# A change to a kernel

A Trainium2 kernel in raw Bass for eight cores. Each change is traced through the code before it is run; then its result is given, and at the end why.

## The inputs

From the reference program:

~~~python
kernel_name = 'mk_hybrid_d1_jaxref_1024_317c5b'
~~~

The reference program's inputs, by name, type and shape, before any split over the cores:

~~~text
L0_attn_a_x: float32 [8, 2048, 1024]
L0_attn_a_q_proj_weight: float32 [1024, 1024]
L0_attn_a_k_proj_weight: float32 [1024, 1024]
L0_attn_a_v_proj_weight: float32 [1024, 1024]
L0_attn_a_o_proj_weight: float32 [1024, 1024]
L0_attn_b_Wq: float32 [1024, 1024]
L0_attn_b_Wv: float32 [1024, 1024]
L0_attn_b_Wg: float32 [1024, 1024]
L0_attn_b_Wo: float32 [1024, 1024]
L0_attn_b_beta: float32 [16]
L0_attn_b_ln_gamma: float32 [1024]
L0_attn_b_ln_beta: float32 [1024]
L0_ffn_gw1: float32 [256, 1024]
L0_ffn_gb1: float32 [256]
L0_ffn_gw2: float32 [8, 256]
L0_ffn_gb2: float32 [8]
L0_ffn_qWm: float32 [1024, 1024]
L0_ffn_qU: float32 [8, 1024, 16]
L0_ffn_qS: float32 [8, 16]
L0_ffn_qV: float32 [8, 16, 1024]
L0_ffn_qb: float32 [1024]
L0_ffn_kWm: float32 [1024, 1024]
L0_ffn_kU: float32 [8, 1024, 16]
L0_ffn_kS: float32 [8, 16]
L0_ffn_kV: float32 [8, 16, 1024]
L0_ffn_kb: float32 [1024]
L0_ffn_vWm: float32 [1024, 1024]
L0_ffn_vU: float32 [8, 1024, 16]
L0_ffn_vS: float32 [8, 16]
L0_ffn_vV: float32 [8, 16, 1024]
L0_ffn_vb: float32 [1024]
L0_ffn_oWm: float32 [1024, 1024]
L0_ffn_oU: float32 [8, 1024, 16]
L0_ffn_oS: float32 [8, 16]
L0_ffn_oV: float32 [8, 16, 1024]
L0_ffn_ob: float32 [1024]
~~~

## The kernel

This version passes the check below. Parts that the changes do not touch are left out, as marked.

~~~python
import numpy as np
import ml_dtypes
import concourse.bass as bass
import concourse.mybir as mybir
from concourse.bass_utils import run_bass_kernel_spmd
F32 = mybir.dt.float32
BF16 = mybir.dt.bfloat16
AF = mybir.ActivationFunctionType
ALU = mybir.AluOpType
AX = mybir.AxisListType
D = 1024
T = 2048
ND = 8
NT = 16
NP = 8
DH = 64
CH = 512
QU = 256
EPS = 1e-5
ASCALE = float(DH) ** -0.5
NRING = 6
NLN = 4
VP = 132
PG = 67
FFN = ("f1", "f2")
PREV = {"a": "x", "f1": "a", "b": "f1", "f2": "b"}
# ... lines 27 to 31 left out
PVBANKS = (6,)
# ... lines 33 to 42 left out
NXO = {"x": 4, "a": 4, "f1": 4, "b": 4, "f2": 4}
UBASE = {"a": 0, "f1": 64, "b": 128, "f2": 192}
TLAT, CLAT = 5.0, 3.0
C_MM = 0.2165
C_MMH = 0.11
C_SWITCH = 0.096
VBY = (0, 2, 4, 6)
# ... lines 50 to 55 stand in the diff
LATE = -2
WARM_FROM = 4.0
C_PV = 0.245
LAT = {"DMA": 0.0, "PE": 0.12, "ACT": 0.1, "DVE": 0.08, "POOL": 0.1, "SP": 0.05}
def sets_of(L):
# ... lines 61 to 73 left out
def ev(*key):
    return ("e",) + key
class Job:
    def __init__(self, key, eng, dur, prio, pre):
        self.key, self.eng, self.dur, self.prio = key, eng, dur, prio
# ... lines 79 to 82 left out
        self.key, self.n, self.each, self.prio = key, n, each, prio
# ... lines 84 to 88 left out
        self.bank = None
class Plan:
# ... lines 91 to 93 left out
        self.order = {e: [] for e in ("PE", "ACT", "DVE", "POOL", "SP", "DMA")}
# ... lines 95 to 98 left out
    def job(self, key, eng, dur, prio, pre=(), nbytes=0):
        assert key not in self.jobs, key
        j = Job(key, eng, dur, prio, [x for x in pre if x is not None])
        j.nbytes = nbytes
        self.jobs[key] = j
    def group(self, key, n, prio, pre, eng, dur, epre=(), each=C_MM, step=1, hold=()):
# ... lines 105 to 109 left out
    def run(self):
# ... lines 111 to 156 left out
            return tiles[si]["L"] if si == 0 or si < nS and tiles[si]["L"] == tiles[si - 1]["L"] else tiles[si - 1]["L"]
# ... lines 158 to 178 left out
                if si == 0 or tiles[si - 1]["L"] == t["L"] or ("E", si - 1) in done:
# ... lines 180 to 182 left out
                same = si + 1 < nS and tiles[si + 1]["L"] == tiles[si]["L"]
# ... lines 184 to 256 left out
        def usable(g):
# ... lines 258 to 264 left out
            if g.key[0] == "V" and g.hold and not all(k in done for k in g.hold):
                idle = [b for b in allb if bank_busy[b] is None]
                prv = PREV[g.key[1]]
# ... lines 268 to 315 left out
                    att = False
        self.time = now
def on_dma(key):
    if key[0] == "T":
        return key[1] in DMA_T and DMA_T[key[1]] <= key[2] < 12
# ... lines 321 to 326 stand in the diff
        return (L == "x" and key[2] < 4) or (L in ("a", "f1") and key[2] >= LASTROW) or L == "b"
    if k == "V":
        return L == "a" and key[2] < 4
    if k == "XV":
        return True
    return False
def build_plan():
    P = Plan()
    job, group = P.job, P.group
# ... lines 336 to 338 left out
    for L in ("a", "f1", "f2"):
# ... lines 340 to 349 left out
    P.units = units
    P.uidx = uidx
# ... lines 352 to 355 left out
    P.utile = {}
    for u, (L, p, c) in enumerate(units):
        n = c + 1 if L == "a" else 8
        for m in range(n):
# ... lines 360 to 378 left out
            if m == n - 1:
                job(("ue", u), "DVE", 0.72, -2000,
                    [("PV", i)] + ([("C", "", u - 2)] if u >= 2 else []))
                if on_dma(("C", "", u)):
                    job(("C", "", u), "SP", 0.08, -500, [("ue", u)], 65536)
                    job(ev("C", "", u), "DMA", 0, 0, [("C", "", u)])
                    continue
                group(("C", "", u), 2, -500 + pos[(L, p, c)] * 1e-3, [("ue", u)], "DVE", 0.3, each=0.055)
    def ctx_ready(L, t):
        return [ev("C", "", uidx[(L, p, t // 2)]) for p in range(NP)]
# ... lines 389 to 396 stand in the diff
            job(("T", L, t), "SP", 0.08, prio, [("ln2", L, t)], 262144)
            job(ev("T", L, t), "DMA", 0, prio, [("T", L, t)])
            return
        e = where(("T", L, t))
        group(("T", L, t), ND, prio, [("ln2", L, t)], e, 1.02 if e == "ACT" else 0.7, each=0.055, step=8)
    for t in range(NT):
        due = pos[("a", 0, t // 2)] - 0.4 + 0.01 * (t % 2)
        job(("xl", "x", t), "SP", 0.08, due, [("Q", "a", 4, 0)] if 8 <= t < 12 else [("ln2", "x", t - 4)] if t >= 12 else [ev("T", "x", 3)] if t >= 4 else [], 524288)
        norm("x", t, due, [("xl", "x", t)])
    sqn = [0]
    P.sqslot, P.sqbefore = {}, {}
# ... lines 408 to 421 left out
        if L in FFN:
# ... lines 423 to 437 left out
    L = "a"
# ... lines 439 to 465 left out
        for key in vkeys(L, t):
# ... lines 467 to 471 left out
    def out_proj(L, due, free0, w, dst_first=()):
        nx = NXO[L]
# ... lines 474 to 504 left out
    for L in FFN:
        B = UBASE[L]
        prv = PREV[L]
# ... lines 508 to 528 left out
        for j in range(2):
            job(("wv", L, j), "POOL", 1.2, B - 3 + j, wvfree[j], 2097152)
        job(("gl", L), "SP", 0.08, B - 2.5, kt_lo, 1048576)
        job(("vd", L), "POOL", 1.2, B - 2.8, kt_hi, 524288)
        job(("vb", L), "SP", 0.08, B - 2.2, kt_hi, 524288)
        for x in "kq":
            job(("lvt" + x, L), "POOL", 1.2, B - 2.7, misc_free, 524288)
        job(("lvto", L), "POOL", 1.2, B - 1.7, misc_free + xnm_free, 524288)
# ... lines 537 to 551 stand in the diff
            for key in vkeys(L, t):
                q = key[3]
                w = vwidth(L, t, q)
                group(key, ND + 1, (B - 0.9 if q == 0 else pos[(L, VBY[q], 0)] - VJ) + 0.01 * t,
                      [ev("T", prv, t), ("wv", L, q // 2)], "DVE", 0.7 if w == CH else 0.42,
                      epre=[("vb", L)] + vfree, hold=[ev("XV", L, t // 4), ("luv", L)],
# ... lines 558 to 568 left out
        for it in items:
            kind, p = it
# ... lines 571 to 614 left out
        for p in range(NP):
            for s in range(2):
                guard(L, "K", p, s, pos[(L, p, 0)] - (KD if p else GLATE))
                guard(L, "Q", p, s, pos[(L, p, 4 * s)] - (QD if p or s else GLATE))
                neg(L, p, s, 0)
        job(("obl", L), "SP", 0.08, B + 40, allx, 524288)
        weo = [ev("EO", L, b, j) for b in range(ND) for j in range(2)]
# ... lines 622 to 627 stand in the diff
    job(("bw", "q"), "POOL", 1.2, B - 8, [lastu("f1", p) for p in range(4)], 4194304)
    job(("bw", "g"), "POOL", 1.2, B - 7, [lastu("f1", 7)], 4194304)
    job(("wo", "b"), "POOL", 1.2, B - 10, [k for t in range(NT) for k in vkeys("f1", t)], 4194304)
    att_end = lastu("f1", 7)
    for c in range(4):
        b0 = B + 8 * c
# ... lines 634 to 674 left out
    def wait_ge(self, sem, v):
        if v and v > self.seen.get(sem.name, 0):
            self.seen[sem.name] = v
            self.e.wait_ge(sem, v)
def build_program():
    nc = bass.Bass("TRN2", target_bir_lowering=False)
    P = build_plan()
# ... lines 682 to 713 left out
    def sb(name, shape, dt):
        return nc.alloc_sbuf_tensor(name, shape, dt)
    XA = sb("XA", [128, 16384], BF16)
    XB = sb("XB", [128, 16384], BF16)
    KT = sb("KT", [128, 16384], BF16)
# ... lines 719 to 724 left out
    WOT = {"a": W2, "f1": W2, "b": W1, "f2": W1}
    IDENTB = sb("IDENTBs", [128, 128], BF16)
    ONES = sb("ONESs", [128, 128], BF16)
    TRI = sb("TRIs", [128, 128], BF16)
    SELP = sb("SELPs", [128, 8], F32)
    CST = sb("CST", [128, 54], F32)
    FBQ, FBK = CST[:, 0:8], CST[:, 8:16]
# ... lines 732 to 739 stand in the diff
    CAR = sb("CAR", [128, 8], F32)
    SM = sb("SM", [128, 96], F32)
    NEGC = sb("NEGC", [128, 64], F32)
    KMX = sb("KMX", [128, 64], F32)
    RC = sb("RC", [128, 8], F32)
    PRT = sb("PRT", [128, 128], F32)
    LNS = sb("LNS", [128, 16 * NLN], F32)
    STT = [LNS[:, 16 * i:16 * i + 12] for i in range(NLN)]
    MV = [LNS[:, 16 * i + 12:16 * i + 14] for i in range(NLN)]
    RSD = [LNS[:, 16 * i + 14:16 * i + 16] for i in range(NLN)]
    MISC = sb("MISC", [128, 22 * 1024], BF16)
# ... lines 751 to 753 left out
    WK = [mi(6), mi(7)]
    WQ = [mi(8), mi(9)]
    RAW = [mi(10, 2).bitcast(F32), mi(12, 2).bitcast(F32)]
    LVT = {"k": mi(14), "q": mi(15), "o": mi(18)}
    LU = {"k": mi(16), "q": mi(17), "o": mi(19)}
    SQ = [MISC[:, 20480 + i * 512:20480 + (i + 1) * 512] for i in range(3)]
# ... lines 760 to 766 stand in the diff
    XVV = KT[:, 14336:16384]
    YB = [[MISC[:, i * 4096 + d * 512:i * 4096 + (d + 1) * 512] for d in range(ND)] for i in range(2)]
    YQ = [MISC[:, 8192 + d * 512:8192 + (d + 1) * 512] for d in range(ND)]
    ST = [mi(12 + i).bitcast(F32) for i in range(2)]
    BM = [mi(14 + i).bitcast(F32) for i in range(3)]
# ... lines 772 to 777 left out
    BK = [PSD[i // 2][:, (i % 2) * 512:(i % 2) * 512 + 512] for i in range(6)] + [PSX[0][:], PSX[1][:]]
    GB = BK[PVBANKS[0]]
    ZW = GB
    GA = GB[:, 256:512]
# ... lines 782 to 791 left out
    def xo(L, t):
        s_ = t % NXO[L]
        if L == "x":
            if 4 <= t < 8:
                return KT[:, 8192 + 2048 * s_:8192 + 2048 * (s_ + 1)].bitcast(F32)
            return mi(10 + 2 * s_, 2).bitcast(F32)
        return ARE[ARENA[L][0]][:, s_ * 2048:(s_ + 1) * 2048].bitcast(F32)
    def xn(L, t):
        if L in ("x", "a"):
            return mi(18 + t % 2)
        if L == "b":
            return mi(19 + t % 2)
        o = 8192 + (t % 2) * 1024
        return ARE[ARENA[L][0]][:, o:o + 1024]
# ... lines 806 to 820 left out
    n = {}
    def number(keys):
        for i, k in enumerate(keys):
            n[k] = i + 1
    pe = P.order["PE"]
# ... lines 826 to 837 stand in the diff
    def landed(keys):
        for i, k in enumerate(keys):
            nd[k] = 16 * (i + 1)
    for s_ in range(4):
        landed([k for k in P.order["SP"] if k[0] == "xl" and k[1] == "x" and k[2] % 8 == s_])
        landed([k for k in P.order["SP"] if k[0] == "xl" and k[1] == "x" and k[2] % 8 == s_ + 4])
        landed([k for k in P.order["SP"] if k[0] == "xl" and k[1] != "x" and k[2] % NXO[k[1]] == s_])
# ... lines 845 to 853 left out
        nd[k] = 16 * (i // 2 + 1)
    for i, L in enumerate(("a", "f1", "f2")):
        for j in range(2):
            nd[("wv", L, j)] = 16 * (i + 1)
    for i, L in enumerate(FFN):
        for k in ("gl", "vd", "vb", "lvtk", "lvtq", "lvto", "ruv", "ruk", "ruq", "obl"):
            nd[(k, L)] = 16 * (i + 1)
    sem = nc.alloc_semaphore
    tF, tS, tP, tG = sem("t_group"), sem("t_score"), sem("t_pv"), sem("t_gate")
    vE, vU, vL1, vL2, vPR = sem("v_empty"), sem("v_unit"), sem("v_ln1"), sem("v_ln2"), sem("v_pool")
# ... lines 864 to 875 stand in the diff
    dTT = [sem(f"d_tt{i}") for i in range(2)]
    dCT = [sem(f"d_ct{i}") for i in range(2)]
    dRW = [sem(f"d_raw{i}") for i in range(2)]
    dWK = [sem(f"d_wk{i}") for i in range(2)]
    dWQ = [sem(f"d_wq{i}") for i in range(2)]
    dWV = [sem(f"d_wv{i}") for i in range(2)]
    dWO = [sem("d_woa"), sem("d_wob")]
    dGL, dVD, dVB, dOB = sem("d_gl"), sem("d_vd"), sem("d_vb"), sem("d_obl")
    dLV = {x: sem("d_lvt" + x) for x in "kqo"}
    dRU = {x: sem("d_ru" + x) for x in "vkq"}
    dBW = {x: sem("d_bw" + x) for x in "vqg"}
    dCI, dCO, dC1, dC2 = sem("d_ident"), sem("d_const"), sem("d_ones"), sem("d_tri")
    NCO = 10
    dn = {}
    for s_ in range(2):
# ... lines 891 to 894 left out
    def transposed(t, key):
        if on_dma(key):
            t.wait_ge((dTT if key[0] == "T" else dCT)[key[2] % 2], dn[key])
        else:
            t.wait_ge(tF, n[key])
    def emptied(t, key):
        if on_dma(key):
# ... lines 902 to 907 stand in the diff
    fidx = {"f1": 0, "f2": 1}
    with nc.Block("main") as blk:
        @blk.tensor
        def _(t_):
            t = Eng(t_)
            mm = t_.matmul
# ... lines 914 to 916 left out
                if before[0] == "E":
                    t.wait_ge(aX, before[1] + 1)
                else:
                    emptied(t, before)
# ... lines 921 to 927 stand in the diff
                    emptied(t, ("T", PREV[L], a[0]))
                    t.wait_ge(dWV[a[1] // 2], nd[("wv", L, a[1] // 2)])
                elif k == "XV":
                    xready(t, L, a[0])
                    t.wait_ge(dVD, nd[("vd", L)])
                elif k in ("K", "Q"):
                    xready(t, L, a[1])
                    if L == "a":
                        s = load_of(a[1])
                        d_ = (dWK if k == "K" else dWQ)[wslot[(a[0], s)]]
                        t.wait_ge(d_, nd[("w" + k.lower(), L, a[0], s)])
# ... lines 939 to 941 left out
                elif k in ("EK", "EQ"):
                    t.wait_ge(dLV[k[1].lower()], nd[("lvt" + k[1].lower(), L)])
                    t.wait_ge(vLU, n[("lu" + k[1].lower(), L)])
                elif k == "EO":
                    t.wait_ge(dLV["o"], nd[("lvto", L)])
                    t.wait_ge(vLO, fidx[L] + 1)
                elif k == "N":
                    x, p, s = a
                    if L in FFN:
                        t.wait_ge(gSA, n[("sa", L, x, p, s)])
                    else:
                        t.wait_ge(gSQ, n[("sq", L, x, p, s)])
# ... lines 954 to 978 left out
            def atom(key, i, o):
# ... lines 980 to 984 left out
                if k == "PS":
                    return mm(o[:, i:i + 1], xn(L, a[0])[:, i * 128:(i + 1) * 128], ONES[:, 0:1],
                              start=True, stop=True)
                if k == "C":
                    return t_.transpose(o.bitcast(BF16)[:, i * 128:(i + 1) * 128],
                                        CTOK[a[0] % 2][:, i * 128:(i + 1) * 128], IDENTB[:])
                if k == "V":
# ... lines 992 to 998 stand in the diff
                    return mm(o[:, 0:w], xt(L, i, m * 128, 128),
                              WVT[L][:, i * 1024 + c0:i * 1024 + c0 + w], start=st, stop=sp)
                if k == "XV":
                    return mm(o, VD[:, i * 128:(i + 1) * 128], xt(L, i, a[0] * CH, CH), start=st, stop=sp)
# ... lines 1003 to 1018 left out
                if k == "O":
                    m, j = a
                    if L == "b" and m >= 12:
                        t.wait_ge(gBA, n[("ba", 3, i)])
# ... lines 1023 to 1035 left out
            for st in pe:
                k = st[0]
                if k == "F":
                    _, key, i0, i1, before = st
# ... lines 1040 to 1045 left out
                    for i in range(i0, i1):
                        ins = atom(key, i, o)
                    if i1 == P.groups[key].n:
                        ins.then_inc(tF, 1)
                elif k == "S":
# ... lines 1051 to 1059 left out
                    for kb in range(2):
                        ks = KT[:, p * 2048 + (2 * c["m"] + kb) * 128:p * 2048 + (2 * c["m"] + kb + 1) * 128]
                        q0 = 128 if c["diag"] and kb else 0
                        for h in range(2):
                            ins = mm(pd[:, h * 512 + kb * 256 + q0:h * 512 + kb * 256 + 256],
                                     ks[64 * h:64 * h + 64, :], q[64 * h:64 * h + 64, q0:],
                                     start=True, stop=True, tile_position=(64 * h, 0))
                    ins.then_inc(tS, 1)
                elif k == "PV":
                    i = st[1]
                    c = tiles[i]
                    L, p, u = c["L"], c["p"], c["u"]
                    o = pvb(u)
                    r = RING[i % NRING]
                    if c["first"]:
# ... lines 1075 to 1081 stand in the diff
                        t.wait_ge(gMK, n[("mk", i)])
                    else:
                        t.wait_ge(aX, i + 1)
                    for kb in range(2):
                        for qb in range(2):
                            if c["diag"] and kb > qb:
                                continue
                            for h in range(2):
                                w = r[:, h * 512 + kb * 256 + qb * 128:h * 512 + kb * 256 + qb * 128 + 128]
                                g0 = 2 * qb * PG + 66 * h
                                ins = mm(o[:, g0:g0 + 65], w, vhead(2 * c["m"] + kb, 2 * p + h),
                                         start=c["first"] and kb == 0 and qb == 0 and h == 0,
                                         stop=c["last"] and kb == 1 and qb == 1 and h == 1)
                    ins.then_inc(tP, 1)
                elif k == "WARM":
                    bank_left(st[2])
                    mm(BK[st[1]], IDENTB[:], IDENTB[:].unsqueeze(1).broadcast_to([128, 4, 128]),
# ... lines 1099 to 1110 stand in the diff
                    t.wait_ge(aG, 3 * fidx[L] + 2)
# ... lines 1112 to 1118 stand in the diff
            s = Eng(s_)
            nself = [0]
            s_.dma_start(ONES[:], dr["ONES"][:]).then_inc(dC1, 16)
            s_.dma_start(TRI[:], dr["TRI"][:]).then_inc(dC2, 16)
            for dst, name in ((SELP[:], "SELP"), (FBQ, "fbq"),
                              (FBK, "fbk"), (GB1, "gb1"), (GB2, "gb2"), (FS, "fS"), (BETA, "bbeta"),
                              (GAM, "bgam"), (BET, "bbet"), (GW2[:], "gw2")):
                s_.dma_start(dst, dr[name][:]).then_inc(dCO, 16)
            s.wait_ge(gZO, 1)
            for st in P.order["ACT"]:
                k = st[0]
                if k == "E":
# ... lines 1131 to 1133 left out
                    s.wait_ge(gNG, n[("neg", L, p, set_of(L, c["c"] // 2))])
# ... lines 1135 to 1138 left out
                    s_.activation(RING[i % NRING], PSD[P.slot[i]][:], AF.Exp, bias=NEGC[:, nc_:nc_ + 1],
                                  scale=ASCALE if L == "a" else 1.0).then_inc(aX, 1)
# ... lines 1141 to 1159 left out
                elif k == "ysq":
                    _, c, d = st
                    emptied(s, ("bq", "b", c, d))
                    if c >= 1:
                        s.wait_ge(tF, n[("bs", "b", c - 1, 1)])
                    s_.activation(YQ[d], YB[c % 2][d], AF.Square).then_inc(aYQ, 1)
                elif k == "lam":
                    s.wait_ge(dCO, 16 * NCO)
                    s_.activation(LAM[:], BETA, AF.Sigmoid).then_inc(aLM, 1)
                elif k == "bw1":
                    _, c, d = st
# ... lines 1171 to 1174 left out
                    if pd_[0] >= 0:
                        s.wait_ge(vA2, n[("ba2",) + pd_])
                    s_.activation(ZW, BM[0], AF.Identity, bias=BET[:, d:d + 1],
                                  scale=NGAM[:, d:d + 1]).then_inc(aBW, 1)
                elif k == "bst2":
                    c = st[1]
                    s.wait_ge(vB1, c + 1)
                    s_.activation(BM[1], BM[1], AF.Ln, bias=EPSC).then_inc(aSF, 1)
                    nself[0] += 1
                    s.wait_ge(aSF, nself[0])
                    s_.activation(BM[2], BM[1], AF.Exp, scale=-0.5).then_inc(aB2, 1)
                elif k == "g3":
                    L = st[1]
                    s.wait_ge(tG, 2 * fidx[L] + 1)
# ... lines 1189 to 1199 stand in the diff
            nself = [0]
            ngate = [0]
            car_at = {}
            def chain(ins):
                nself[0] += 1
                ins.then_inc(vSF, 1)
            def join():
                v.wait_ge(vSF, nself[0])
            def gchain(ins):
                ngate[0] += 1
                ins.then_inc(vG, 1)
            def gjoin():
                v.wait_ge(vG, ngate[0])
            for st in P.order["DVE"]:
                k = st[0]
                if k == "ngam":
                    v.wait_ge(dCO, 16 * NCO)
                    v_.tensor_scalar(NGAM[:], GAM, -1.0, None, ALU.mult).then_inc(vNG, 1)
                if k == "e":
                    key = st[1:]
                    kind, L, a = key[0], key[1], key[2:]
                    o = BK[P.groups[key].bank]
                    v.wait_ge(tF, n[key])
                    if kind == "T":
                        ins = v_.tensor_copy(tdst(L, a[0]), o.bitcast(BF16).rearrange("p (a n) -> p a n", a=ND))
                    elif kind == "PS":
                        ins = v_.tensor_copy(PRT[:, a[0] * 8:(a[0] + 1) * 8], o[:, 0:ND])
                    elif kind == "V":
                        c0, w = a[1] * QU, vwidth(L, a[0], a[1])
                        dst = vtile(a[0], a[1], w)
                        src = o[:, 0:w].rearrange("p (a h n) -> p a h n", h=2, n=DH)
                        if L in FFN:
                            v.wait_ge(dVB, nd[("vb", L)])
                            ins = v_.tensor_add(dst, src, VB[:, c0:c0 + w].rearrange(
                                "p (a h n) -> p a h n", h=2, n=DH))
                        else:
                            ins = v_.tensor_copy(dst, src)
                    elif kind == "K":
                        p, cc = a
                        dst = KT[:, p * 2048 + cc * CH:p * 2048 + (cc + 1) * CH]
                        if L in FFN:
# ... lines 1241 to 1246 left out
                            ins = v_.tensor_scalar(dst, o, FBK[:, p:p + 1], None, ALU.add)
                        else:
# ... lines 1249 to 1251 left out
                            ins = v_.tensor_copy(dst, o)
                    elif kind == "Q":
                        p, cc = a
                        dst = ctx(L, p, cc * CH, CH)
                        if L in FFN:
# ... lines 1257 to 1259 left out
                            ins = v_.tensor_scalar(dst, o, FBQ[:, p:p + 1], ASCALE, ALU.add, ALU.mult)
                        else:
                            ins = v_.tensor_copy(dst, o)
                    elif kind == "N":
                        x, p, s = a
                        kc = kcol(x, p, s)
                        ins = v_.reduce_max(KMX[:, kc:kc + 1], o, AX.X)
                    elif kind in ("EK", "EQ"):
# ... lines 1268 to 1274 left out
                        ins = v_.tensor_add(w[:, i * 512:(i + 1) * 512], o,
                                            RAW[rawslot[raw]][:, i * 512:(i + 1) * 512])
                    elif kind == "EO":
# ... lines 1278 to 1282 left out
                        ins = v_.tensor_add(WOT[L][:, b * 1024 + j * 512:b * 1024 + (j + 1) * 512], o,
                                            RAW[rawslot[raw]][:, j * 512:(j + 1) * 512])
                    elif kind == "C":
                        L2, p, c = units[a[0]]
                        ins = v_.tensor_copy(ctx(L2, p, c * QU, QU), o.bitcast(BF16)[:, 0:QU])
                    elif kind == "O":
# ... lines 1289 to 1293 left out
                        ins = v_.tensor_add(x, o, x)
                    elif kind == "bv":
# ... lines 1296 to 1306 left out
                        ins = v_.tensor_tensor_scan(ST[d % 2], LAM[:, d:d + 1].broadcast_to([128, CH]),
                                                    o, init, ALU.mult, ALU.add)
                    elif kind == "bq":
# ... lines 1310 to 1315 left out
                        ins = v_.tensor_tensor(YB[c % 2][d], o, ST[d % 2], ALU.mult)
                    elif kind == "bs":
                        c, w = a
                        if c >= 1 and w == 0:
                            v.wait_ge(aBW, n[("bw1", c - 1, 7)])
                        elif c >= 1:
                            v.wait_ge(aB2, c)
                        ins = v_.tensor_scalar(BM[w], o, 1.0 / D, None, ALU.mult)
                    ins.then_inc(vE, 1)
                elif k == "ue":
# ... lines 1326 to 1336 left out
                    v_.tensor_tensor(CTOK[u % 2].rearrange("p (g n) -> p g n", g=4), acc[:, :, 0:DH],
                                     rc.unsqueeze(2).broadcast_to([128, 4, DH]), ALU.mult).then_inc(vU, 1)
                elif k == "ln1":
                    _, L, tt = st
                    if L == "x":
                        v.wait_ge(dXX[tt % 8], nd[("xl", L, tt)])
# ... lines 1343 to 1348 stand in the diff
                    chain(ins)
                    join()
                    v_.bn_aggr(MV[tt % NLN], STT[tt % NLN]).then_inc(vL1, 1)
                elif k == "ln2":
                    _, L, tt = st
                    v.wait_ge(vL1, n[("ln1", L, tt)])
                    v.wait_ge(gRS, n[("rs", L, tt)])
                    if tt >= 2:
                        transposed(v, ("T", L, tt - 2))
                        if L in ("a", "b") and tt - 2 >= PSROW:
                            v.wait_ge(tF, n[("PS", L, tt - 2)])
                    elif L == "a":
                        transposed(v, ("T", "x", 14 + tt))
                    v_.tensor_scalar(xn(L, tt), xo(L, tt), MV[tt % NLN][:, 0:1], RSD[tt % NLN][:, 1:2],
                                     ALU.subtract, ALU.mult).then_inc(vL2, 1)
                elif k == "pr":
                    _, L, tt = st
                    emptied(v, ("T", L, tt))
                    v_.reduce_sum(PRT[:, tt * 8:(tt + 1) * 8], tdst(L, tt), AX.X).then_inc(vPR, 1)
                elif k == "bst1":
# ... lines 1369 to 1371 left out
                    if c >= 1:
                        v.wait_ge(vA1, n[("ba1", c - 1, 7)])
# ... lines 1374 to 1380 left out
                elif k == "ba1":
                    _, c, d = st
                    v.wait_ge(aB2, c + 1)
                    pd_ = (c, d - 2) if d >= 2 else (c - 1, d + 6)
                    if pd_[0] >= 0:
                        v.wait_ge(gBA, n[("ba",) + pd_])
                    v_.scalar_tensor_tensor(Z1[d % 2], YB[c % 2][d], GAM[:, d:d + 1], BM[2],
                                            ALU.mult, ALU.mult).then_inc(vA1, 1)
                elif k == "ba2":
                    _, c, d = st
                    v.wait_ge(vA1, n[("ba1", c, d)])
                    v.wait_ge(aBW, n[("bw1", c, d)])
                    v_.tensor_add(Z1[d % 2], Z1[d % 2], ZW).then_inc(vA2, 1)
                elif k == "g1":
                    L = st[1]
                    for tt in range(NT):
                        if tt < PSROW:
                            v.wait_ge(vPR, n[("pr", PREV[L], tt)])
# ... lines 1399 to 1401 left out
                elif k == "g0":
                    L = st[1]
                    v.wait_ge(dGL, nd[("gl", L)])
                    for tt in (14, 15):
                        transposed(v, ("T", PREV[L], tt))
                    if L == "f1":
                        for p in range(NP):
# ... lines 1409 to 1457 stand in the diff
                    gjoin()
                    v.wait_ge(dRW[rawslot[raw]], nd[raw])
                    for tt in (14, 15):
                        transposed(v, ("T", PREV[L], tt))
                    v_.tensor_scalar(LU["o"], RAW[rawslot[raw]], SM[:, 63:64], None,
                                     ALU.mult).then_inc(vLO, 1)
        @blk.gpsimd
        def _(g_):
            g = Eng(g_)
            nself = [0]
            def chain(ins):
                nself[0] += 1
                ins.then_inc(gSF, 1)
            def join():
                g.wait_ge(gSF, nself[0])
            def ones_columns():
# ... lines 1474 to 1479 stand in the diff
                k = st[0]
                if k == "rs":
                    _, L, tt = st
# ... lines 1483 to 1490 stand in the diff
                    emptied(g, (x, L, p, cc))
                    if st in P.sqbefore:
                        g.wait_ge(tF, n[P.sqbefore[st]])
                    src = KT[:, p * 2048 + cc * CH:p * 2048 + (cc + 1) * CH] if x == "K" else ctx(L, p, cc * CH, CH)
                    g_.tensor_mul(SQ[slot], src, src).then_inc(gSQ, 1)
                elif k == "sa":
                    _, L, x, p, s = st
                    c0, c1 = sets_of(L)[s]
                    g.wait_ge(gSQ, n[("sq", L, x, p, c1)])
                    a = SQ[P.sqslot[(L, x, p, c0)]]
                    g_.tensor_add(a, a, SQ[P.sqslot[(L, x, p, c1)]]).then_inc(gSA, 1)
                elif k == "neg":
                    _, L, p, s = st
# ... lines 1504 to 1524 left out
                    g_.tensor_scalar(NEGC[:, j:j + 1], NEGC[:, j:j + 1],
                                     -(ASCALE if L == "a" else 1.0), None, ALU.mult).then_inc(gNG, 1)
                elif k == "mk":
# ... lines 1528 to 1531 left out
                    g_.tensor_mul(r, r, TRI[:].unsqueeze(1).unsqueeze(1).broadcast_to([128, 2, 2, 128])
                                  ).then_inc(gMK, 1)
                elif k == "ob":
                    _, L, tt = st
                    g.wait_ge(dXL[tt % NXO[L]], nd[("xl", L, tt)])
                    g.wait_ge(dOB, nd[("obl", L)])
                    g_.tensor_add(xo(L, tt), xo(L, tt), obias(L)).then_inc(gOB, 1)
                elif k == "ba":
                    _, c, d = st
                    g.wait_ge(vA2, n[("ba2", c, d)])
                    emptied(g, ("bg", "b", c, d))
                    if c == 0:
# ... lines 1544 to 1549 stand in the diff
                    ones_columns().then_inc(gVO, 1)
                elif k == "wv":
                    _, L, j = st
                    if L == "f1":
                        for tt in range(NT):
                            g.wait_ge(tF, n[("V", "a", tt, 2 * j)])
                    elif L == "f2":
                        for jj in range(2):
                            g.wait_ge(tF, n[("O", "f1", 15, jj)])
# ... lines 1559 to 1562 left out
                elif k == "wo":
                    L = st[1]
                    if L == "a":
                        g.wait_ge(vE, n[ev("V", "a", 7, 2)])
                    else:
                        for tt in range(NT):
                            for key in vkeys("f1", tt):
                                g.wait_ge(tF, n[key])
# ... lines 1571 to 1573 left out
                elif k in ("wk", "wq"):
                    _, L, p, s = st
# ... lines 1576 to 1582 left out
                    dst = (WK if k == "wk" else WQ)[i % 2]
# ... lines 1584 to 1613 left out
        def _(p_):
# ... lines 1615 to 1626 left out
            for st in P.order["SP"]:
                k = st[0]
                if k == "xl":
                    _, L, tt = st
                    nx = NXO[L]
                    if L == "x":
                        if tt >= 12:
                            q.wait_ge(vL2, n[("ln2", L, tt - 4)])
                        elif tt >= 8:
                            q.wait_ge(tF, n[("Q", "a", 4, 0)])
                            q.wait_ge(vL2, n[("ln2", L, tt - 8)])
                        elif tt >= 4:
                            emptied(q, ("T", "x", 3))
                    else:
                        if L in FFN:
                            projections_over(q, L)
                        elif L == "a":
                            for p in range(NP):
                                for cc in range(2):
                                    for x in "KQ":
                                        q.wait_ge(tF, n[(x, L, p, cc)])
                            for t2 in range(8):
                                for key in vkeys(L, t2):
                                    q.wait_ge(tF, n[key])
                        else:
                            for x in ("bv", "bq", "bg"):
                                for c in range(2):
                                    for d in range(ND):
                                        q.wait_ge(tF, n[(x, "b", c, d)])
# ... lines 1656 to 1669 stand in the diff
                    L, p, c = units[u]
                    q.wait_ge(vU, u + 1)
                    p_.dma_start(ctx(L, p, c * QU, QU).rearrange("p (a n) -> p a n", a=2), CTOK[u % 2],
                                 transpose=True).then_inc(dCT[u % 2], 16)
                elif k == "xs":
                    _, L, tt = st
# ... lines 1676 to 1679 left out
                elif k == "gl":
# ... lines 1681 to 1683 left out
                    else:
                        q.wait_ge(tF, n[("bv", "b", 3, 7)])
                    p_.dma_start(GW1, dr["gw1"][:]).then_inc(dGL, 16)
                elif k == "vb":
# ... lines 1688 to 1690 left out
                    else:
                        q.wait_ge(tF, n[("bg", "b", 3, 7)])
# ... lines 1693 to 1701 left out
                elif k == "raw":
                    _, L, kind, p = st
# ... lines 1704 to 1710 left out
                    if i >= 2:
                        _, L2, kind2, p2 = P.rawseq[i - 2]
# ... lines 1713 to 1775 left out
~~~

## The check

Each version is built for the chip and then run in the instruction-level simulator with its race detector on. The run must end, and the outputs must be finite and agree with the reference within bounds. A version can fail by a data race, a semaphore race, a deadlock, NaN or inf, wrong values, a read of memory that it has not written, or a refusal by the build. The simulator fills memory that was never written with NaN and refuses most reads of bytes that still belong to an earlier tile.

## Change 1, to the kernel above

~~~diff
--- before.py
+++ after.py
@@ -50,6 +50,8 @@
 C_S = 0.216
 C_WARM = 0.32
 PSROW = 12
+GD = 5
+LNA = {"a": (14,), "b": (12, 13, 14)}
 FULL = 4
 HALFC = 5
 LASTROW = 14
@@ -321,6 +323,8 @@
     return key[0] == "C" and key[2] >= 64 and DMA_C
 def on_act(key):
     k, L = key[0], key[1]
+    if k == "ln2":
+        return key[2] in LNA.get(L, ())
     if k == "bg":
         return True
     if k == "T":
@@ -389,8 +393,9 @@
     def norm(L, t, prio, pre):
         two = [("ln2", L, t - NLN)] if t >= NLN else [("ln2", PREV[L], 16 - NLN + t)] if L != "x" else []
         job(("ln1", L, t), "DVE", 1.7, prio - 0.02, pre + two)
-        job(("rs", L, t), "POOL", 0.85, prio - 1000, [("ln1", L, t)])
-        job(("ln2", L, t), "DVE", 1.2 if L in FFN else 0.95, prio - 0.03,
+        wa = on_act(("ln2", L, t))
+        job(("rs", L, t), "POOL", 1.2 if wa else 0.85, prio - 1000, [("ln1", L, t)])
+        job(("ln2", L, t), "ACT" if wa else "DVE", 1.2 if L in FFN else 0.95, prio - (1500 if wa else 0.03),
             [("rs", L, t)] + ([("T", L, t - 2)] if t >= 2 else [("T", "x", 14 + t)] if L == "a" else [])
             + ([("PS", L, t - 2)] if L in ("a", "b") and t - 2 >= PSROW else []))
         if on_dma(("T", L, t)):
@@ -537,15 +542,17 @@
         for i, x in enumerate("vkq"):
             job(("ru" + x, L), "SP", 0.08, B - 2.6 + 0.01 * i, ring_free, 524288)
         job(("g1", L), "DVE", 0.4, B - 5, [("pr", prv, t) if t < PSROW else ev("PS", prv, t) for t in range(NT)])
-        job(("g0", L), "DVE", 3.2, -3000, [("g1", L), ("gl", L), ("T", prv, 14), ("T", prv, 15)])
-        job(("g2", L), "PE", 0.6, B - 5, [("g0", L)])
+        job(("g0", L), "DVE", 2.8, -3000, [("g1", L), ("gl", L), ("T", prv, 14), ("T", prv, 15)])
+        job(("gp", L), "POOL", 3.2, -3000, [("g1", L), ("gl", L), ("T", prv, 14), ("T", prv, 15)])
+        job(("g2", L), "PE", 1.0, B - 5, [("g0", L), ("gp", L)])
         job(("g3", L), "ACT", 0.5, -3000, [("g2", L)])
         job(("g4", L), "PE", 0.6, B - 5, [("g3", L)])
-        job(("g5", L), "DVE", 1.0, -3000, [("g4", L)])
+        job(("g5", L), "DVE", 1.4, -3000, [("g4", L)])
         job(("g6", L), "ACT", 0.3, -3000, [("g5", L)])
-        job(("g7", L), "DVE", 1.5, -3000, [("g6", L)])
+        job(("g7", L), "DVE", 0.75, -3000, [("g6", L)])
         for i, x in enumerate("vkq"):
-            job(("lu" + x, L), "DVE", 1.1, -2900 + i, [("g7", L), ("ru" + x, L)])
+            job(("lu" + x, L), "ACT" if x == "v" else "DVE", 1.1 if x == "v" else 0.8, -2900 + i,
+                [("g7", L), ("ru" + x, L)])
         for c in range(4):
             group(("XV", L, c), ND, B - 1 + 0.01 * c, xT(L, c) + [("vd", L)], "ACT", 0.8)
         for t in range(NT):
@@ -622,6 +629,7 @@
         out_proj(L, lambda t, B=B: B + (48 + 1.1 * t if t < 12 else 63 + 0.02 * t), allx, weo)
     P.rawseq = [r[0] for r in rawseq]
     B = UBASE["b"]
+    job(("et",), "ACT", 1.4, -1400, [("bw1", 3, 7), ev("bg", "b", 3, 7)])
     job(("ngam",), "DVE", 0.1, 20, [ev("V", "a", 8, 0)])
     job(("lam",), "ACT", 1.5, 0, [lastu("f1", 7)])
     job(("bw", "v"), "POOL", 1.2, B - 9, [lastu("f1", p) for p in range(4)], 4194304)
@@ -732,8 +740,8 @@
     GB1, GB2 = CST[:, 16:18], CST[:, 18:26]
     FS = CST[:, 26:30]
     BETA, GAM, BET = CST[:, 30:38], CST[:, 38:46], CST[:, 46:54]
-    PW = sb("PW", [128, 3], F32)
-    HALF, MHALF, EPSC = PW[:, 0:1], PW[:, 1:2], PW[:, 2:3]
+    PW = sb("PW", [128, 5], F32)
+    HALF, MHALF, EPSC, ONE, FIRST = (PW[:, i:i + 1] for i in range(5))
     GW2 = sb("GW2s", [128, 16], F32)
     LAM = sb("LAM", [128, 8], F32)
     NGAM = sb("NGAM", [128, 8], F32)
@@ -760,7 +768,7 @@
     CTOK = [MISC[:, 22016 + i * 256:22016 + (i + 1) * 256] for i in range(2)]
     RU = {x: mi(2 * i, 2).bitcast(F32) for i, x in enumerate("vkq")}
     GW1 = KT[:, 0:4096].bitcast(F32)
-    GP = SQ[0].bitcast(F32)
+    GP, GPP, GPQ = (SQ[i].bitcast(F32) for i in range(3))
     VD = KT[:, 10240:11264]
     LUV = KT[:, 11264:12288]
     VB = KT[:, 12288:14336].bitcast(F32)
@@ -826,12 +834,13 @@
     number([x[1] for x in pe if x[0] == "F" and x[3] == P.groups[x[1]].n])
     number([k for k in P.order["DVE"] if k[0] == "e"])
     number([k for k in P.order["ACT"] if k[0] == "e"])
-    for e, kind in (("DVE", "ln1"), ("DVE", "ln2"), ("DVE", "pr"), ("DVE", "ba2"), ("DVE", "ba1"),
+    for e, kind in (("DVE", "ln1"), ("DVE", "ln2"), ("ACT", "ln2"), ("DVE", "pr"), ("DVE", "ba2"), ("DVE", "ba1"),
                     ("DVE", "bst1"), ("DVE", "bst3"), ("ACT", "bst2"), ("ACT", "ysq"),
                     ("POOL", "rs"), ("POOL", "sq"), ("POOL", "sa"), ("POOL", "mk"), ("POOL", "neg"), ("POOL", "ob"),
                     ("ACT", "bw1"), ("POOL", "ba")):
         number([k for k in P.order[e] if k[0] == kind])
-    number([k for k in P.order["DVE"] if k[0] in ("luv", "luk", "luq")])
+    number([k for k in P.order["DVE"] if k[0] in ("luk", "luq")])
+    number([k for k in P.order["ACT"] if k[0] == "luv"])
     assert [k for k in P.order["DVE"] if k[0] == "ue"] == [("ue", u) for u in range(len(units))]
     assert [k for k in P.order["ACT"] if k[0] == "E"] == [("E", i) for i in range(len(tiles))]
     nd = {}
@@ -864,12 +873,12 @@
     vG, vLU, vLO, vB1, vB3 = (sem("v_gate"), sem("v_lu"), sem("v_luo"), sem("v_bst1"), sem("v_bst3"))
     vGP = sem("v_gate_products")
     vA1, vA2, vSF, vNG = sem("v_ba1"), sem("v_ba2"), sem("v_self"), sem("v_ngam")
-    aBW = sem("s_bw1")
+    aBW, aL2, aLU, aET = sem("s_bw1"), sem("s_ln2"), sem("s_luv"), sem("s_table")
     aX, aE, aG, aYQ, aB2, aLM, aSF = (sem("s_exp"), sem("s_empty"), sem("s_gate"), sem("s_ysq"),
                                       sem("s_bst2"), sem("s_lam"), sem("s_self"))
-    gRS, gSQ, gMK, gNG, gOB, gBA, gZO, gSF, gVO, gSA = (
+    gRS, gSQ, gMK, gNG, gOB, gBA, gZO, gSF, gVO, gSA, gGP = (
         sem("g_rstd"), sem("g_sq"), sem("g_mask"), sem("g_neg"), sem("g_ob"), sem("g_ba"),
-        sem("g_zero"), sem("g_self"), sem("g_vone"), sem("g_sum"))
+        sem("g_zero"), sem("g_self"), sem("g_vone"), sem("g_sum"), sem("g_gate_products"))
     dXL = [sem(f"d_xl{i}") for i in range(4)]
     dXS = [sem(f"d_xs{i}") for i in range(4)]
     dXX = [sem(f"d_xx{i}") for i in range(8)]
@@ -902,6 +911,8 @@
             transposed(t, key)
             return
         t.wait_ge(aE if on_act(key) else vE, n[ev(*key)])
+    def normed(t, L, tt):
+        t.wait_ge(aL2 if on_act(("ln2", L, tt)) else vL2, n[("ln2", L, tt)])
     def xready(t, L, c):
         for tt in range(4 * c, 4 * c + 4):
             emptied(t, ("T", PREV[L], tt))
@@ -921,7 +932,7 @@
             def operands(key):
                 k, L, a = key[0], key[1], key[2:]
                 if k in ("T", "PS"):
-                    t.wait_ge(vL2, n[("ln2", L, a[0])])
+                    normed(t, L, a[0])
                     if k == "PS":
                         t.wait_ge(dC1, 16)
                 elif k == "V":
@@ -992,7 +1003,7 @@
                     m, q = a
                     c0, w = q * QU, vwidth(L, m, q)
                     if i == ND:
-                        t.wait_ge(vLU, n[("luv", L)])
+                        t.wait_ge(aLU, n[("luv", L)])
                         emptied(t, ("XV", L, m // 4))
                         return mm(o[:, 0:w], XVV[:, m * 128:(m + 1) * 128], LUV[:, c0:c0 + w],
                                   start=False, stop=True)
@@ -1075,7 +1086,7 @@
                         if u >= len(PVBANKS):
                             t.wait_ge(vU, u - len(PVBANKS) + 1)
                         if u in (64, 128):
-                            t.wait_ge(vG, 12 * fidx[L] + 2)
+                            t.wait_ge(vG, 10 * fidx[L] + 3)
                     for kb in range(2):
                         emptied(t, vkey(L, 2 * c["m"] + kb, p))
                     if c["diag"]:
@@ -1099,12 +1110,16 @@
                        start=True, stop=True)
                 elif k == "g2":
                     L = st[1]
-                    t.wait_ge(vGP, fidx[L] + 1)
+                    t.wait_ge(dCO, 16 * NCO)
                     if L == "f2":
                         t.wait_ge(vA2, n[("ba2", 3, 7)])
                     t.wait_ge(vU, P.uidx[("a" if L == "f1" else "f1", 7, 7)] + 1)
+                    mm(GB[:, 8:16], FIRST.broadcast_to([128, 128]), GB2, start=True, stop=False)
+                    t.wait_ge(vGP, fidx[L] + 1)
+                    t.wait_ge(gGP, fidx[L] + 1)
                     for i in range(2):
-                        ins = mm(GB[:, i:i + 1], GP[:, i * 128:(i + 1) * 128], HALF, start=True, stop=True)
+                        for j, part in enumerate((GP, GPP)):
+                            ins = mm(GB[:, i:i + 1], part[:, i * 128:(i + 1) * 128], ONE, start=j == 0, stop=j == 1)
                     ins.then_inc(tG, 1)
                 elif k == "g4":
                     L = st[1]
@@ -1112,7 +1127,7 @@
                     t.wait_ge(dCO, 16 * NCO)
                     for i in range(2):
                         ins = mm(GB[:, 8:16], SM[:, 8 + i:9 + i].broadcast_to([128, 128]),
-                                 GW2[:, i * 8:(i + 1) * 8], start=(i == 0), stop=(i == 1))
+                                 GW2[:, i * 8:(i + 1) * 8], start=False, stop=(i == 1))
                     ins.then_inc(tG, 1)
         @blk.scalar
         def _(s_):
@@ -1189,11 +1204,26 @@
                     s.wait_ge(dCO, 16 * NCO)
                     for i in range(2):
                         s_.activation(SM[:, 8 + i:9 + i], GB[:, i:i + 1], AF.Relu,
-                                      bias=GB1[:, i:i + 1], scale=2.0 / T).then_inc(aG, 1)
+                                      bias=GB1[:, i:i + 1], scale=1.0 / T).then_inc(aG, 1)
                 elif k == "g6":
                     L = st[1]
-                    s.wait_ge(vG, 12 * fidx[L] + 4)
-                    s_.activation(SM[:, 32:40], SM[:, 16:24], AF.Exp, bias=SM[:, 31:32]).then_inc(aG, 1)
+                    s.wait_ge(vG, 10 * fidx[L] + 5)
+                    s_.activation(SM[:, 34:36], SM[:, 32:34], AF.Exp).then_inc(aG, 1)
+                elif k == "ln2":
+                    _, L, tt = st
+                    s.wait_ge(gRS, n[("rs", L, tt)])
+                    transposed(s, ("T", L, tt - 2))
+                    if tt - 2 >= PSROW:
+                        s.wait_ge(tF, n[("PS", L, tt - 2)])
+                    s_.activation(xn(L, tt), xo(L, tt), AF.Identity, bias=RSD[tt % NLN][:, 0:1],
+                                  scale=RSD[tt % NLN][:, 1:2]).then_inc(aL2, 1)
+                elif k == "luv":
+                    L = st[1]
+                    s.wait_ge(vG, 10 * fidx[L] + 10)
+                    s.wait_ge(dRU["v"], nd[("ruv", L)])
+                    s_.activation(LUV, RU["v"], AF.Copy, scale=SM[:, 60:61]).then_inc(aLU, 1)
+                elif k == "et":
+                    s_.activation(SM[:, 40:41], EPSC, AF.Exp).then_inc(aET, 1)
         @blk.vector
         def _(v_):
             v = Eng(v_)
@@ -1343,6 +1373,9 @@
                     else:
                         for j in range(2):
                             emptied(v, ("O", L, tt, j))
+                    two = (L, tt - NLN) if tt >= NLN else (PREV.get(L), 16 - NLN + tt)
+                    if on_act(("ln2",) + two):
+                        normed(v, *two)
                     x = xo(L, tt)
                     for j in range(2):
                         ins = v_.bn_stats(STT[tt % NLN][:, 6 * j:6 * j + 6], x[:, j * 512:(j + 1) * 512])
@@ -1409,49 +1442,45 @@
                             for x in "KQ":
                                 v.wait_ge(tF, n[("N", "a", x, p, 3)])
                     gjoin()
-                    for dt in range(ND):
+                    for dt in range(GD):
                         w = GW1[:, dt * 256:(dt + 1) * 256]
-                        to = GP if dt == ND - 1 else GA
+                        to = GP if dt == GD - 1 else GA
                         if dt == 0:
                             ins = v_.tensor_scalar(to, w, SM[:, 0:1], None, ALU.mult)
                         else:
                             join()
                             ins = v_.scalar_tensor_tensor(to, w, SM[:, dt:dt + 1], GA, ALU.mult, ALU.add)
-                        if dt < ND - 1:
+                        if dt < GD - 1:
                             chain(ins)
                     ins.then_inc(vGP, 1)
                 elif k == "g5":
                     L = st[1]
                     v.wait_ge(tG, 2 * fidx[L] + 2)
-                    gchain(v_.tensor_add(SM[:, 16:24], GB[:, 8:16], GB2))
+                    gchain(v_.tensor_mul(SM[:, 64:72], GB[:, 8:16], SELP[:]))
+                    gchain(v_.max(SM[:, 24:32], GB[:, 8:16]))
                     gjoin()
-                    gchain(v_.max(SM[:, 24:32], SM[:, 16:24]))
+                    gchain(v_.reduce_sum(SM[:, 26:27], SM[:, 64:72], AX.X))
                     gjoin()
-                    gchain(v_.tensor_scalar(SM[:, 31:32], SM[:, 24:25], -1.0, None, ALU.mult))
-                    gchain(v_.tensor_scalar(SM[:, 40:48], SM[:, 16:24], SM[:, 25:26], None, ALU.is_ge))
+                    gchain(v_.tensor_scalar(SM[:, 32:34], SM[:, 25:27], SM[:, 24:25], None, ALU.subtract))
+                    gchain(v_.tensor_scalar(SM[:, 48:49], SM[:, 26:27], SM[:, 25:26], None, ALU.is_ge))
+                    gjoin()
+                    gchain(v_.tensor_scalar(SM[:, 49:53], FS, SM[:, 48:49], None, ALU.mult))
                 elif k == "g7":
                     L = st[1]
+                    v.wait_ge(aG, 3 * fidx[L] + 3)
+                    gchain(v_.tensor_scalar(SM[:, 56:57], SM[:, 34:35], 1.0, None, ALU.add))
                     gjoin()
-                    v.wait_ge(aG, 3 * fidx[L] + 3)
-                    gchain(v_.tensor_mul(SM[:, 48:56], SM[:, 32:40], SM[:, 40:48]))
+                    gchain(v_.reciprocal(SM[:, 57:58], SM[:, 56:57]))
                     gjoin()
-                    gchain(v_.reduce_sum(SM[:, 56:57], SM[:, 48:56], AX.X))
-                    gchain(v_.tensor_mul(SM[:, 64:72], SM[:, 48:56], SELP[:]))
+                    gchain(v_.tensor_scalar(SM[:, 60:64], SM[:, 49:53], SM[:, 35:36], SM[:, 57:58],
+                                            ALU.mult, ALU.mult))
                     gjoin()
-                    gchain(v_.reduce_sum(SM[:, 57:58], SM[:, 64:72], AX.X))
-                    gchain(v_.reciprocal(SM[:, 58:59], SM[:, 56:57]))
-                    gjoin()
-                    gchain(v_.tensor_mul(SM[:, 59:60], SM[:, 57:58], SM[:, 58:59]))
-                    gjoin()
-                    gchain(v_.tensor_scalar(SM[:, 60:64], FS, SM[:, 59:60], None, ALU.mult))
-                    gjoin()
-                elif k in ("luv", "luk", "luq"):
+                elif k in ("luk", "luq"):
                     x, L = k[2], st[1]
                     gjoin()
                     v.wait_ge(dRU[x], nd[("ru" + x, L)])
                     i = "qkvo".index(x)
-                    dst = LUV if x == "v" else LU[x]
-                    v_.tensor_scalar(dst, RU[x], SM[:, 60 + i:61 + i], None, ALU.mult).then_inc(vLU, 1)
+                    v_.tensor_scalar(LU[x], RU[x], SM[:, 60 + i:61 + i], None, ALU.mult).then_inc(vLU, 1)
                 elif k == "luo":
                     L = st[1]
                     raw = ("raw", L, "U", 0)
@@ -1474,6 +1503,10 @@
                 return g_.memset(VT[:].rearrange("p (a n) -> p a n", n=VP)[:, :, DH:DH + 1], 1.0)
             g_.memset(HALF, 0.5)
             g_.memset(MHALF, -0.5)
+            g_.memset(ONE, 1.0)
+            chain(g_.memset(FIRST, 0.0))
+            join()
+            g_.memset(PW[0:1, 4:5], 1.0)
             ones_columns()
             g_.memset(EPSC, EPS).then_inc(gZO, 1)
             for st in P.order["POOL"]:
@@ -1483,8 +1516,13 @@
                     g.wait_ge(vL1, n[("ln1", L, tt)])
                     chain(g_.tensor_scalar(RSD[tt % NLN][:, 0:1], MV[tt % NLN][:, 1:2], EPS, None, ALU.add))
                     join()
-                    g_.tensor_tensor(RSD[tt % NLN][:, 1:2], RSD[tt % NLN][:, 0:1], MHALF,
-                                     ALU.pow).then_inc(gRS, 1)
+                    ins = g_.tensor_tensor(RSD[tt % NLN][:, 1:2], RSD[tt % NLN][:, 0:1], MHALF, ALU.pow)
+                    if on_act(("ln2", L, tt)):
+                        chain(ins)
+                        join()
+                        ins = g_.tensor_scalar(RSD[tt % NLN][:, 0:1], MV[tt % NLN][:, 0:1],
+                                               RSD[tt % NLN][:, 1:2], -1.0, ALU.mult, ALU.mult)
+                    ins.then_inc(gRS, 1)
                 elif k == "sq":
                     _, L, x, p, cc = st
                     slot = P.sqslot[(L, x, p, cc)]
@@ -1544,6 +1582,27 @@
                         for tt in range(12, 16):
                             g.wait_ge(dXS[tt % NXO["f1"]], nd[("xs", "f1", tt)])
                     g_.tensor_mul(ctx("b", d, c * CH, CH), Z1[d % 2], GT[c % 2][d]).then_inc(gBA, 1)
+                elif k == "gp":
+                    L = st[1]
+                    g.wait_ge(dGL, nd[("gl", L)])
+                    for tt in (14, 15):
+                        transposed(g, ("T", PREV[L], tt))
+                    if L == "f1":
+                        for p in range(NP):
+                            for x in "KQ":
+                                g.wait_ge(tF, n[("N", "a", x, p, 3)])
+                    g.wait_ge(vG, 10 * fidx[L] + 1)
+                    for dt in range(GD, ND):
+                        w = GW1[:, dt * 256:(dt + 1) * 256]
+                        ins = g_.tensor_scalar(GPP if dt == GD else GPQ, w, SM[:, dt:dt + 1], None, ALU.mult)
+                        if dt > GD:
+                            chain(ins)
+                            join()
+                            ins = g_.tensor_add(GPP, GPP, GPQ)
+                        if dt < ND - 1:
+                            chain(ins)
+                            join()
+                    ins.then_inc(gGP, 1)
                 elif k == "vone":
                     for d in range(ND):
                         g.wait_ge(gBA, n[("ba", 3, d)])
@@ -1656,14 +1715,14 @@
                         if tt >= nx:
                             q.wait_ge(dXS[tt % nx], nd[("xs", L, tt - nx)])
                             if L != "f2":
-                                q.wait_ge(vL2, n[("ln2", L, tt - nx)])
+                                normed(q, L, tt - nx)
                         if L != "a":
                             q.wait_ge(dXS[tt % NXO[PREV[L]]], nd[("xs", PREV[L], tt)])
                     p_.dma_start(xo(L, tt), dr[SRC[L]][tt * 128:(tt + 1) * 128, :]
                                  ).then_inc(dXX[tt % 8] if L == "x" else dXL[tt % nx], 16)
                 elif k == "T":
                     _, L, tt = st
-                    q.wait_ge(vL2, n[("ln2", L, tt)])
+                    normed(q, L, tt)
                     p_.dma_start(tdst(L, tt), xn(L, tt), transpose=True).then_inc(dTT[tt % 2], 16)
                 elif k == "C":
                     u = st[2]
~~~

### Trace

1. Hunks in order.
   - Constants `GD = 5` and `LNA`. `on_act` moves some `ln2` of "a" and "b" to ACT.
   - `norm` changes engine and durations.
   - The gate plan adds `gp` on POOL. `luv` moves to ACT, and an `et` job is added.
   - `PW` grows to 5 columns (`ONE`, `FIRST`). `GPP`, `GPQ` take SQ[1], SQ[2].
   - Numbering is split. New semaphores are `aL2, aLU, aET, gGP`. The `normed` helper is added.
   - PE: `V` waits `aLU`, the PV threshold becomes 10f+3, `g2` gains a bias matmul before its `vGP` wait, and `g4` loses its start.
   - ACT: `g3` scale, `g6`, `ln2`, `luv`, `et`. DVE: `ln1` wait, `g0`, `g5`, `g7`. POOL: memsets, `rs`, `gp`. SP: `normed`.

2. Do the vG thresholds count right? `g1` stands in omitted lines. Its share follows from the old total of 12, with 4 in `g5` and 7 in `g7`, which leaves 1. The new count is mul 2, max 3, reduce_sum 4, subtract 5, is_ge 6, FS mul 7, add 8, reciprocal 9, final 10. PV waits 10f+3, after both reads of GB. `g6` waits 10f+5, the subtract. `luv` waits 10f+10. `gp` waits 10f+1, the sums. All agree.

3. Is the new gate arithmetic the same? SM24 is the maximum, SM25 the second, and SM26 is overwritten with each partition's own logit after a `gjoin`. SM34 = exp(second−max) and SM35 = exp(own−max). The result is FS·mask·SM35/(1+SM34), the old top-two softmax. HALF with 2/T became ONE with 1/T, which is equal.

4. Is SM reused safely between f1 and f2? SM32:34 in f2 is rewritten by DVE after f1's `g7` waited on `aG`. SM60 is read by ACT in `luv`. `aLU` releases the V matmuls, whose evacuation DVE awaits long before f2's `g7`. `et` writes only SM40, which no printed instruction now reads.

5. Is ACT `ln2` right? `rs` forms rstd in RSD1, joins, then −mean·rstd in RSD0. Identity with that bias and scale gives (x−mean)·rstd. For a,14 the slot is 14%4 = 2, and the next user is f1,2. Its `ln1` computes `two` = ("a",14) and calls `normed`, so MV and RSD are not replaced early. For b,12..14 there is no next user, since f2 runs no `norm`. PE and SP use `normed`. The `xs` branch is largely omitted and settles nothing.

6. Does `gp` on POOL race with SQ or GW1? It waits `dGL`, the N groups for f1, and vG for SM. Trips: dt=5 writes GPP, joins; dt=6 writes GPQ, joins, adds, joins; dt=7 writes GPQ, joins, and the add carries gGP. `g2` waits `gGP`. A later K evacuation over KT would have to follow `gp`; part of that evacuation's waits is omitted, so that stays undecided.

7. Is FIRST fully written? Zero fill, join, then partition 0 gets 1.0, all before the `gZO` increment. ACT waits `gZO`, and PE has since waited on ACT results. The matmul with it broadcast as lhsT yields GB2's row 0 on every output partition, the intended bias.

8. Where does that bias matmul stand? The lines run `t.wait_ge(dCO, ...)`, for f2 `vA2`, then `vU`, then `mm(GB[:, 8:16], FIRST...)`, and only then `t.wait_ge(vGP, ...)`. `GB = BK[6]` and `GA = GB[:, 256:512]`, so both are in one 2 KiB bank: GB[:,8:16] is bytes 32..63 and GA is bytes 1024..2047, on all 128 partitions. DVE `g0` writes GA at dt=0, reads and rewrites it at dt=1..3, and reads it at dt=4 into GP. Its completion is published by vGP.

9. Does another wait order the two? `vU` reaching 64 means the last attention unit of "a" was normalised, which says nothing of `g0`. The f2 wait on `vA2` covers the older ZW use of the bank. `dCO` is a constant load. The plan makes `g2` depend on `g0`, but a plan is a list order per engine, not a semaphore. PE may therefore write bank 6 while DVE reads or writes GA there. The Trainium skill's PSUM page says that a TensorE write and a VectorE access to the same bank and quadrant at once collide even on disjoint columns, so the differing bytes do not close this. The previous version placed its vGP wait ahead of every g2 matmul.

10. Does the bias survive to `g4`? After it, the loop issues GB[:,0:1] with `start=j == 0`: True, False; then GB[:,1:2]: True, False. The same PSUM page says a first_mm matmul clears the bits of the whole bank in the written quadrants. After the first such start the bits of columns 8..15 are clear, though their data remain. `g4` at i=0 has `start=False`, so it overwrites columns 8..15; i=1 accumulates. The logits then lack GB2, finite but wrong unless gb2 is zero or its effect is within the bounds. The input values are not printed.

11. Remaining places. `tensor_mul` of GB and SELP has one PSUM input. Pool touches only SBUF. The PE reads of GP and GPP follow vGP and gGP. ACT `luv` waits `dRU["v"]`, and the V matmul waits `aLU` before reading LUV. No cycle appears: `gp` needs `g1`, and `g2` needs both halves.

12. Two faults sit in `g2`. The unordered access to bank 6 would be met while the first gate runs, with no semaphore excluding it. The dropped bias is met only at the final comparison and depends on gb2. The forecast is a data race by PSUM bank conflict between the bias matmul and `g0`'s GA accumulation, with wrong values as the second candidate should the detector look only at bytes.

Verdict before the run: it fails with a data race (chance of passing: 17 in 100).

### Result

The version failed with a data race.

~~~text
PsumBankConflict: PSUM bank conflict (core 0): PE WRITE(psx0) and the earlier DVE WRITE(psx0) both use PSUM bank 6, partitions 0-31, and nothing orders them: the earlier instruction is DVE instruction #551 and engine PE is only synchronized with DVE instructions through #546.
Prior Instruction I-29100 : DVE TensorScalarPtr out=[dt.float32@psx0_set+256:[[512, 128], [1, 256]]] in=[dt.float32@KT_set+768:[[8192, 128], [1, 256]], dt.float32@SM_set+3:[[96, 128], [1, 1]], dt.float32@psx0_set+256:[[512, 128], [1, 256]]] op0=AluOpType.mult reverse0=False op1=AluOpType.add reverse1=False apply_transpose=False is_tensor_scalar_addr=False is_scalar_tensor_tensor=True is_tensor_tensor_scan=False negate_second_output=False  update:S[v_self]++1
Current Instruction I-5825 :  PE Matmult out=[dt.float32@psx0_set+8:[[512, 128], [1, 8]]] in=[dt.float32@CST_set+18:[[54, 128], [1, 8]], dt.float32@PW_set+4:[[5, 128], [0, 128]]] start_tensor_calc=True stop_tensor_calc=False tile_size=(128, 128) tile_position=(0, 0) 
~~~

## Trying a fix

Steps 8 and 9 found this: the PE write is the `FIRST` matmul at psx0+8; DVE #551, with SM+3 and KT+768, is `g0` at dt=3, while PE is synchronized only through #546. Both gate-product waits must precede it. Step 10's bank-clearing starts are mended too.

~~~diff
--- before.py
+++ after.py
@@ -1115,10 +1115,10 @@
                         t.wait_ge(vA2, n[("ba2", 3, 7)])
                     t.wait_ge(vU, P.uidx[("a" if L == "f1" else "f1", 7, 7)] + 1)
-                    mm(GB[:, 8:16], FIRST.broadcast_to([128, 128]), GB2, start=True, stop=False)
                     t.wait_ge(vGP, fidx[L] + 1)
                     t.wait_ge(gGP, fidx[L] + 1)
+                    mm(GB[:, 8:16], FIRST.broadcast_to([128, 128]), GB2, start=True, stop=False)
                     for i in range(2):
                         for j, part in enumerate((GP, GPP)):
-                            ins = mm(GB[:, i:i + 1], part[:, i * 128:(i + 1) * 128], ONE, start=j == 0, stop=j == 1)
+                            ins = mm(GB[:, i:i + 1], part[:, i * 128:(i + 1) * 128], ONE, start=False, stop=j == 1)
                     ins.then_inc(tG, 1)
                 elif k == "g4":
~~~

`vGP` now orders every DVE access to GA before the first PE write. The bias matmul is the only start in bank 6, so columns 0 and 1 are overwritten by GP and added to by GPP, and columns 8 to 15 keep GB2 for `g4`. No semaphore count changes. What remains is a fault further on that this one hid, perhaps in the moved `luv` or `ln2` against left-out lines; a pass is more likely. Chance of passing: 80 in 100.

The patched version stopped with an error in the simulator.

~~~text
RuntimeError: I-5830: start=False matmul into psx0 outside an open accumulation group in that PSUM bank (none started, already stopped, or the data belongs to another group): missing start=True?
~~~

### A second try, on top of the first

The bank conflict is no longer reported; the first patch fell short in its flags, and this fault is its own. The message refuses a `start=False` matmul whose bank has no open group. The bias matmul opened one; `g2` at i=0, j=1 then had `stop=j == 1` and closed it, and i=1, j=0 wrote GB[:, 1:2] with `start=False`. I-5830 is likely that matmul: two waits and the bias matmul from I-5825 onward put it there. `g4`, also without a start, would meet the same refusal. The sums must be closed before `g3` reads them, and GB2 must share an open group with the `g4` products. So `g2` gets back its start per column, and the bias matmul opens the group in `g4`, after the `aG` wait.

~~~diff
--- before.py
+++ after.py
@@ -1117,8 +1117,7 @@
                     t.wait_ge(vGP, fidx[L] + 1)
                     t.wait_ge(gGP, fidx[L] + 1)
-                    mm(GB[:, 8:16], FIRST.broadcast_to([128, 128]), GB2, start=True, stop=False)
                     for i in range(2):
                         for j, part in enumerate((GP, GPP)):
-                            ins = mm(GB[:, i:i + 1], part[:, i * 128:(i + 1) * 128], ONE, start=False, stop=j == 1)
+                            ins = mm(GB[:, i:i + 1], part[:, i * 128:(i + 1) * 128], ONE, start=j == 0, stop=j == 1)
                     ins.then_inc(tG, 1)
                 elif k == "g4":
@@ -1126,4 +1125,5 @@
                     t.wait_ge(aG, 3 * fidx[L] + 2)
                     t.wait_ge(dCO, 16 * NCO)
+                    mm(GB[:, 8:16], FIRST.broadcast_to([128, 128]), GB2, start=True, stop=False)
                     for i in range(2):
                         ins = mm(GB[:, 8:16], SM[:, 8 + i:9 + i].broadcast_to([128, 128]),
~~~

Each column of `g2` is now a closed group of two matmuls, and `g4` is one group of three: start with GB2, add, add and stop. `g3` has read columns 0 and 1 before the `aG` wait lets `g4` write the bank, and `tG` still rises once per step. Both `g2` product waits stay ahead of its writes. The remaining risk is a later fault in the moved `ln2`, `luv` or `gp`, not yet reached by a run. Chance of passing: 84 in 100.

The patched version passed the check.

The run confirms both patches together in the simulator; the patched version was not run on a chip. The conflict is cured. Given up is the bias matmul's place ahead of `vGP`, where it could overlap `g0`.

Try 1 says "Both gate-product waits must precede it": only `vGP` must, as `gp` touches no PSUM, and `gGP` could stand before the first GPP matmul. "the only start in bank 6" holds only within the gate; PV starts there too. Try 2's "its own" is partly false: the change's `g4` already lacked an open group. Its "The sums must be closed before `g3` reads them" rests on no message printed here; what the PSUM page says, that a synchronised read may take a partial sum in the middle of a group, it says of the hardware.

## Why change 1 failed

The deciding rule is in the message and on the Trainium skill's PSUM page: two engines in one bank and quadrant collide even on disjoint columns. Before the change, the `vGP` wait stood ahead of all `g2` matmuls and protected these lines. A chip is harmed whenever the accesses overlap: the page reports `PSUM_COLLISION`, mostly wrong reads and mostly dropped VectorE writes.

The refusal of the first patch points to a second fault, which no run of the change itself reached. By its message the simulator lets a `start=False` matmul write only while a group is open in its bank, and a stop closes that group. In the change, `g2` ended on a stop and both `g4` matmuls had `start=False`, so `g4` had no group to join. On a chip the stop has no effect by that page; there the harm is step 10's, a start that clears the bits of the bias columns. The patched version meets both rules: `g2` closes its sums before `g3` reads them, and the bias matmul opens the group in `g4` after the `aG` wait.

The trace in hindsight. Steps 8 and 9 decided it: the bias matmul stands before the `vGP` wait, and no other wait covers `g0`.

Recounting the vG thresholds (3, 5 and 10 per layer), the bytes and the GPP/GPQ trips bears out the numbers in steps 2, 8 and 6. Step 2 infers `g1`'s single increment from the old total of 12, since its lines are left out; step 6 leaves K evacuation open for the same reason.

Step 10's lost bias was never seen as a wrong value: the first run stopped before it, and the second was refused over an accumulation group. Step 10 follows the written-bits, not the simulator's demand for an open group, which `g4` in the change did not meet. The patched version has neither fault. Step 12's doubt about a detector looking only at bytes is settled: it reports by bank and partitions. Its sentence that the dropped bias is met only at the final comparison is false for the simulator: a gate matmul would be refused over an accumulation group before any output is compared.

To carry over. When a matmul is moved ahead of a wait, check every other engine's use of its whole PSUM bank, in the quadrants it writes, up to that wait, and every later `start=True` or stop in that bank before its accumulation ends.
